# Cross-attention, rotary sigmoid self-attention and routed expert MLP over 32 tiles

A Trainium2 kernel in raw Bass, and a series of changes to it. Each change is traced through the code, then its result is given.

Five engine programs run side by side, ordered only by semaphores. `tiles` drives 34 passes over 32 tiles of 128 rows: pass i does most of the cross-attention of tile i, a middle stage for tile i - 1 that runs up to the sigmoids of the second attention, and the rest of that attention, routing and sending for tile i - 2. Most short products go through one PSUM buffer, `shared`, and the tensor engine's `turn` waits for the reader of the previous product before it writes the next one there. Afterwards eight experts are handled in order: the tensor engine transposes the rows and multiplies into `hps` and `ops_`, which lie in `score`, the scalar engine fills `hid`, and the vector engine evacuates `disp`, `eo` and the final rows.

## The inputs

The reference program's inputs, by name, type and shape:

~~~text
x: float32 [128, 32, 256]
ctx_1024: float32 [128, 257, 256]
L0_xattn_Wq: float32 [256, 256]
L0_xattn_bq: float32 [256]
L0_xattn_Wk: float32 [256, 256]
L0_xattn_bk: float32 [256]
L0_xattn_Wv: float32 [256, 256]
L0_xattn_bv: float32 [256]
L0_xattn_Wo: float32 [256, 256]
L0_xattn_bo: float32 [256]
L0_attn_q_w: float32 [256, 256]
L0_attn_q_b: float32 [256]
L0_attn_k_w: float32 [256, 256]
L0_attn_k_b: float32 [256]
L0_attn_v_w: float32 [256, 256]
L0_attn_v_b: float32 [256]
L0_attn_o_w: float32 [256, 256]
L0_attn_o_b: float32 [256]
L0_attn_qn_scale: float32 [256]
L0_attn_kn_scale: float32 [256]
L0_ffn_gate_w: float32 [256, 8]
L0_ffn_gate_b: float32 [8]
L0_ffn_w1: float32 [8, 256, 1024]
L0_ffn_b1: float32 [8, 1024]
L0_ffn_w2: float32 [8, 1024, 256]
L0_ffn_b2: float32 [8, 256]
~~~

## The kernel

This version passes the check below. Parts that the changes do not touch are left out, as marked.

~~~python
from contextlib import ExitStack
import numpy as np
import concourse.bass as bass
from concourse import mybir
F32 = mybir.dt.float32
BF16 = mybir.dt.bfloat16
I32 = mybir.dt.int32
ALU = mybir.AluOpType
ACT = mybir.ActivationFunctionType
AX = mybir.AxisListType
P = 128
B, L, D = 128, 32, 256
S = 257
SM = 256
H, HD = 16, 16
C = D // P
TB = P // L
T = B * L // P
HH = H // C
MT = H * L // P
E, CAP, F = 8, 160, 1024
FT = F // P
CR = CAP - P
ROW = 2 * D + 2
SCALE = 1.0 / np.sqrt(HD)
CONST = {}
# ... lines 27 to 31 left out
NCONST = _at
# ... lines 33 to 35 left out
    def put(name, v):
        t[:, CONST[name][0]:CONST[name][1]] = v
# ... lines 38 to 55 left out
def floor0(count):
    return max(count, 0) if isinstance(count, int) else count
def build(nc, a, out):
    ctx = ExitStack()
    with ctx:
        def sb(name, shape, dt=F32):
            return ctx.enter_context(nc.sbuf_tensor(name, shape, dt))
        def ps(name, shape, dt=F32):
            return ctx.enter_context(nc.psum_tensor(name, shape, dt))
        def sem(name):
            return ctx.enter_context(nc.semaphore(name))
        slots = nc.dram_tensor("slots", (E * CAP, ROW), F32, kind="Internal").ap()
# ... lines 68 to 126 left out
        sh_pair = shared[:, :].rearrange("p (c g n) -> p c g n", c=C, g=2)
        names = """const_in weights_in w_done bf_consts scaled zeroed klast_done vlast_done last_ps_free last_ps
            xq_in xr_in xn_stat xn_pow xn_done qt_ps xnT_done q_ps qT_done qbd_in
            k_done k_evac klast_cp v_done v_evac s_done max_done exp_done rsum_done norm_done plast_done
            pt_done pta_evac ptb_evac pv_done ll_ps ext_step att_done
            xrb_done o1_ps x1_step x1_done x1_pow y1_done sq_done rms_step rrms_done x1b_done y1t_ps y1T_done
            qk_ps qk_done qkc_done qks_done rope_done v2_ps v2_done qkt_ps qkT_done qbd2_in s2_ps sig_done
            sm_ps sm_step ssum_done pv2_ps ext2_step att2_done o2_ps x2_step x2_done x2_pow y2_done x2_out
            y2t_ps y2T_done g_ps route_step logit_done ex_done oh_done cum_ps pos_step cum_read seen_done pos_done
            slot_step slot_done sent slots_init slots_zero away_done top_done att_tmp
            ra_in0 ra_in1 w1_in0 w1_in1 ffb_in dt_ps dt_evac h_ps hid_done eo_ps eo_done et_ps fin_done fin_out0 fin_out1
            settled""".split()
        s = {n: sem(n) for n in names}
        ctx_in = [sem("ctx_in0"), sem("ctx_in1")]
        block = ctx.enter_context(nc.Block())
        def settle(eng):
            eng.sem_inc(s["settled"], 1)
        def tiles(*, loop, body):
            body(0)
            body(1)
            with loop(2, T - 1) as i:
                body(i)
            body(T - 1)
            body(T)
            body(T + 1)
        def stages(i):
            if not isinstance(i, int):
                return True, True, True, True
            return i <= T - 2, i <= T - 1, 1 <= i <= T, 2 <= i
        @block.sync
        def _(sp):
            sp.dma_start(const[:, :], a["const"]).then_inc(s["const_in"], 16)
            for dst, src in ((wk, "Wk"), (wq, "Wq"), (wv, "Wv"), (wo, "Wo"), (av, "v_w"), (ao, "o_w")):
                sp.dma_start(dst[:], a[src].rearrange("(c p) n -> p c n", c=C)).then_inc(s["weights_in"], 16)
            sp.dma_start(aqk[:, :, 0:D], a["q_w"].rearrange("(c p) n -> p c n", c=C)).then_inc(s["weights_in"], 16)
            sp.dma_start(aqk[:, :, D:2 * D], a["k_w"].rearrange("(c p) n -> p c n", c=C)).then_inc(s["weights_in"], 16)
            sp.dma_start(gw[:], a["gate_w"].rearrange("(c p) n -> p c n", c=C)).then_inc(s["weights_in"], 16)
            for dst, src in ((b_q, "bq"), (b_k, "bk"), (b_v, "bv"), (qn, "qn"), (kn, "kn")):
                sp.dma_start(dst[:, :], a[src].rearrange("(c p) -> p c", c=C),
# ... lines 166 to 170 left out
            def load_ctx(t, r):
                sp.wait_ge(s["v_done"], floor0(TB * t + 2 * r - 2))
                b = TB * t + 2 * r
                for c in range(C):
                    sp.dma_start(ctxT[:, r, c], a["ctxT"][c * P:(c + 1) * P, bass.ds(b, 2), :]).then_inc(ctx_in[r], 16)
            def load_x(dst, t, done):
                sp.dma_start(dst[:, :], a["x"][bass.ds(P * t, P), :]).then_inc(s[done], 16)
            def send_diag(src, dst, done):
                for h in range(HH):
                    sp.dma_start(dst(h), src(h)).then_inc(s[done], 16)
            def send_queries(t):
                sp.wait_ge(s["qT_done"], t + 1)
                settle(sp)
                sp.wait_ge(s["s_done"], floor0(2 * TB * t))
                settle(sp)
                send_diag(lambda h: qT[HD * h:HD * (h + 1), :, :].rearrange("p c (j q) -> p c j q", j=TB),
                          lambda h: qbd[HD * h:HD * (h + 1), :, :, h, :], "qbd_in")
# ... lines 188 to 192 left out
            send_queries(0)
            def body(i):
                q, xa, s1, s2 = stages(i)
                if q:
                    sp.wait_ge(s["xn_done"], i + 1)
                    load_x(xq, i + 1, "xq_in")
                    load_ctx(i + 1, 0)
                if s1 and xa:
                    sp.wait_ge(s["x1_done"], i)
                    load_x(xr, i, "xr_in")
                if q:
                    load_ctx(i + 1, 1)
                if s2:
                    sp.wait_ge(s["x2_done"], i - 1)
                    sp.dma_start(out[bass.ds(P * (i - 2), P), :], row[:, D:2 * D]).then_inc(s["x2_out"], 16)
                if q:
                    send_queries(i + 1)
                if s1:
                    sp.wait_ge(s["qkT_done"], i)
                    send_diag(lambda h: qkT[HD * h:HD * (h + 1), 0:C, :],
                              lambda h: qbd2[HD * h:HD * (h + 1), :, h, :], "qbd2_in")
            tiles(loop=sp.Fori, body=body)
            sp.wait_ge(s["sent"], 16 * T)
            def load_rows(e, r):
                sp.dma_start(ra[:, r, :], slots[bass.ds(CAP * e, P), :]).then_inc(s[f"ra_in{r}"], 16)
                sp.dma_start(rb[:, r, :], slots[bass.ds(CAP * e + P, CR), :]).then_inc(s[f"ra_in{r}"], 16)
            def load_expert(e, r):
                sp.dma_start(w1[:, r], a["w1"][bass.ds(e, 1), :, :].rearrange("a (c p) f -> p (a c) f", c=C)
                             ).then_inc(s[f"w1_in{r}"], 16)
                sp.dma_start(w2[:, r], a["w2"][bass.ds(e, 1), :, :].rearrange("a (t p) d -> p (a t) d", t=FT)
                             ).then_inc(s[f"w1_in{r}"], 16)
# ... lines 224 to 236 left out
        def _(pe):
# ... lines 238 to 246 left out
            def transpose_queries(t):
                pe.wait_ge(s["xn_done"], t + 1)
                for c in range(C):
                    last = nc.tensor.transpose(sh_c[:, c], xn[:, c * P:(c + 1) * P], k["ident"])
                last.then_inc(s["qt_ps"], 1)
            def project_queries(t):
                pe.wait_ge(s["xnT_done"], t + 1)
                for c in range(C):
                    for n in range(C):
                        last = mm(sh_c[:, c], wq[:, n, c * P:(c + 1) * P], xnT[:, n, :], start=n == 0, stop=n == C - 1)
                last.then_inc(s["q_ps"], 1)
# ... lines 258 to 286 left out
            def b_slot(j):
                return j % 2
# ... lines 289 to 298 left out
            def weighted_values(t, j):
# ... lines 300 to 311 left out
                last.then_inc(s["pv_done"], 1)
            def last_probs(t):
                pe.wait_ge(s["plast_done"], TB * (t + 1))
                for c in range(C):
                    for g in range(2):
                        last = mm(sh_c[:, c], k["spread"][:, g * P:(g + 1) * P],
                                  plast[:, 2 * c + g, :, :].rearrange("p j q -> p (j q)"), start=g == 0, stop=g == 1)
                last.then_inc(s["ll_ps"], 1)
            def project_out(x, w, ready, t, done):
                pe.wait_ge(s[ready], t + 1)
                for c in range(C):
                    last = mm(shared[:, 0:D], x[:, c, :], w[:, c, :], start=c == 0, stop=c == C - 1)
                last.then_inc(s[done], 1)
            def transpose_rows(x, ready, t, done):
                pe.wait_ge(s[ready], t + 1)
                for c in range(C):
                    last = nc.tensor.transpose(sh_c[:, c], x[:, c * P:(c + 1) * P], k["ident"])
                last.then_inc(s[done], 1)
            def project_qk(t):
                pe.wait_ge(s["y1T_done"], t + 1)
                pe.wait_ge(s["scaled"], 2 * C)
                for c in range(C):
                    last = mm(shared[:, :], y1T[:, c, :], aqk[:, c, :], start=c == 0, stop=c == C - 1)
                last.then_inc(s["qk_ps"], 1)
            def transpose_qk(t):
                pe.wait_ge(s["rope_done"], t + 1)
                for c in range(2 * C):
                    last = nc.tensor.transpose(shared[:, c * P:(c + 1) * P], qk[:, c * P:(c + 1) * P], k["ident"])
                last.then_inc(s["qkt_ps"], 1)
            def scores2(t):
                pe.wait_ge(s["qbd2_in"], 16 * HH * (t + 1))
                for c in range(C):
                    for j in range(TB):
                        last = mm(shared[32 * j:32 * j + 32, c * D:(c + 1) * D], qkT[:, C + c, 32 * j:32 * j + 32],
                                  qbd2[:, c, :, 32 * j:32 * j + 32], start=True, stop=True)
                last.then_inc(s["s2_ps"], 1)
            def weight_sums(t):
                pe.wait_ge(s["sig_done"], TB * (t + 1))
                for c in range(C):
                    for g in range(4):
                        last = mm(shared[32 * g:32 * g + 32, c * D:(c + 1) * D], k["ones"][:, 0:32],
                                  wbd[:, 8 * c + 2 * g:8 * c + 2 * g + 2, :].rearrange("p h n -> p (h n)"),
                                  start=True, stop=True)
                last.then_inc(s["sm_ps"], 1)
            def weighted_values2(t):
                pe.wait_ge(s["v2_done"], t + 1)
                for c in range(C):
                    for g in range(4):
                        last = mm(shared[32 * g:32 * g + 32, c * D:(c + 1) * D], v2[:, c * P + 32 * g:c * P + 32 * g + 32],
                                  wbd[:, 8 * c + 2 * g:8 * c + 2 * g + 2, :].rearrange("p h n -> p (h n)"),
                                  start=True, stop=True)
                last.then_inc(s["pv2_ps"], 1)
            def gate(t):
                pe.wait_ge(s["y2T_done"], t + 1)
                for c in range(C):
                    last = mm(shared[:, 0:E], y2T[:, c, :], gw[:, c, :], start=c == 0, stop=c == C - 1)
                last.then_inc(s["g_ps"], 1)
            def positions(t):
                pe.wait_ge(s["oh_done"], t + 1)
                pe.wait_ge(s["seen_done"], t + 1)
                pe.wait_ge(s["bf_consts"], 2)
                mm(shared[:, 0:E], tri_bf[:, :], oh[:, :], start=True, stop=False)
                mm(shared[:, 0:E], ones_bf[:, :], seen[:, :], start=False, stop=True).then_inc(s["cum_ps"], 1)
            reader = ["vlast_done", 1]
            def turn(sem_name, count):
                pe.wait_ge(s[reader[0]], reader[1])
                reader[:] = sem_name, count
            turn("xnT_done", 1)
            transpose_queries(0)
            turn("qT_done", 1)
            project_queries(0)
            keys(0, 0)
            values(0, 0)
            def body(i):
                q, xa, s1, s2 = stages(i)
                t1, t2 = i - 1, i - 2
                if not isinstance(i, int):
                    reader[:] = "sig_done", TB * (i - 1)
                for j in range(TB):
                    ahead = xa and (j < TB - 1 or q)
                    ta, ja = (i, j + 1) if j < TB - 1 else (i + 1, 0)
                    if xa:
                        scores(i, j)
                    if j == 0 and s1:
                        turn("att_tmp", t1 + 1)
                        last_probs(t1)
                    if j == 1 and q:
                        turn("qT_done", i + 2)
                        project_queries(i + 1)
                    if j == 2 and s1:
                        turn("qk_done", t1 + 1)
                        project_qk(t1)
                    if j == 3 and s2:
                        turn("logit_done", t2 + 1)
                        gate(t2)
                    if ahead:
# ... lines 408 to 450 left out
            turn("dt_evac", 0)
            def expert(i, r):
                e = 2 * i + r
                pe.wait_ge(s[f"ra_in{r}"], 32 * (i + 1))
                pe.wait_ge(s["dt_evac"], e)
                for c in range(C):
                    nc.tensor.transpose(dps[:, c, 0:P], ra[:, r, c * P:(c + 1) * P], k["ident"])
                    last = nc.tensor.transpose(dps[:, c, P:CAP], rb[:, r, c * P:(c + 1) * P],
                                               k["ident"][0:CR, 0:CR])
                last.then_inc(s["dt_ps"], 1)
                pe.wait_ge(s["dt_evac"], e + 1)
                pe.wait_ge(s[f"w1_in{r}"], 32 * (i + 1))
                for f in range(FT):
                    if f % 3 == 0:
                        pe.wait_ge(s["hid_done"], floor0(FT * (e - 1) + min(f + 3, FT)))
                    for c in range(C):
                        last = mm(hps[f // 3][:, f % 3, :], w1[:, r, c, f * P:(f + 1) * P], disp[:, c, :],
                                  start=c == 0, stop=c == C - 1)
                    if f % 3 == 2 or f == FT - 1:
                        last.then_inc(s["h_ps"], 1)
                pe.wait_ge(s["eo_done"], e)
                for c in range(C):
                    for f in range(FT):
                        if c == 0:
                            pe.wait_ge(s["hid_done"], FT * e + f + 1)
                        last = mm(ops_[:, c, :], w2[:, r, f, c * P:(c + 1) * P], hid[:, f, :],
                                  start=f == 0, stop=f == FT - 1)
                last.then_inc(s["eo_ps"], 1)
                last = None
                pe.wait_ge(s["eo_done"], e + 1)
                pe.wait_ge(s["fin_done"], e)
                for c in range(C):
                    nc.tensor.transpose(kps[:, 0, c * P:(c + 1) * P], eo[:, c, 0:P], k["ident"])
                    last = nc.tensor.transpose(vps[0:CR, 0, c * P:(c + 1) * P], eo[:, c, P:CAP], k["ident"])
                last.then_inc(s["et_ps"], 1)
            expert(0, 0)
            expert(0, 1)
            with pe.Fori(1, E // 2) as i:
                expert(i, 0)
                expert(i, 1)
        @block.scalar
        def _(act):
            af = nc.scalar.activation
            for r in range(2):
                act.dma_start(w1[:, r], a["w1"][r, :, :].rearrange("(c p) f -> p c f", c=C)).then_inc(s[f"w1_in{r}"], 16)
                act.dma_start(w2[:, r], a["w2"][r, :, :].rearrange("(t p) d -> p t d", t=FT)).then_inc(s[f"w1_in{r}"], 16)
            act.dma_start(b1[:], a["b1"].rearrange("e (t p) -> p e t", t=FT),
                          allow_slow_non_contiguous=True).then_inc(s["ffb_in"], 16)
            act.dma_start(b2[:], a["b2"].rearrange("e (c p) -> p e c", c=C),
                          allow_slow_non_contiguous=True).then_inc(s["ffb_in"], 16)
            act.wait_ge(s["weights_in"], 16 * 21)
            act.wait_ge(s["last_ps"], 1)
            for c in range(C):
                last = af(klast[:, c, :], shared[:, c * P:(c + 1) * P], ACT.Identity, bias=b_k[:, c:c + 1], scale=1.0)
            last.then_inc(s["klast_done"], 1)
            def copy_rows(dst, src, ready, t, done):
                act.wait_ge(s[ready], t + 1)
                af(dst, src, ACT.Copy).then_inc(s[done], 1)
            def queries(t):
                act.wait_ge(s["q_ps"], t + 1)
                act.wait_ge(s["qbd_in"], 16 * HH * t)
                for c in range(C):
                    last = af(qT[:, c, :], sh_c[:, c], ACT.Identity, bias=b_q[:, c:c + 1], scale=1.0)
                last.then_inc(s["qT_done"], 1)
            def exps(t, j):
                b = TB * t + j
                act.wait_ge(s["plast_done"], b)
                for c in range(C):
                    act.wait_ge(s["max_done"], 2 * b + c + 1)
                    for g in range(2):
                        m = 2 * c + g
                        last = af(prob[:, m, :], score[:, m, 0:S], ACT.Exp, bias=nmx[:, m:m + 1], scale=1.0,
                                  accum_out=esum[:, m:m + 1])
                    last.then_inc(s["exp_done"], 1)
            def keys(t, j):
                b = TB * t + j
                act.wait_ge(s["k_done"], b + 1)
                act.wait_ge(s["s_done"], floor0(2 * (b - 1)))
                for c in range(C):
                    last = af(kT[:, j % 2, c, 0:SM], kps[:, c, :], ACT.Identity, bias=b_k[:, c:c + 1], scale=1.0)
                last.then_inc(s["k_evac"], 1)
            def values(t, j):
                b = TB * t + j
                act.wait_ge(s["v_done"], b + 1)
                act.wait_ge(s["pv_done"], floor0(b - 1))
                af(vv[:, j % 2], vps[:, :, :], ACT.Copy).then_inc(s["v_evac"], 1)
            def probsT(t, j):
                b = TB * t + j
                act.wait_ge(s["pt_done"], 2 * b + 2)
                af(probT[:, 1, :, :].rearrange("p n x -> p (n x)"), score[:, 2, :], ACT.Copy).then_inc(s["ptb_evac"], 1)
            def squares(t):
                act.wait_ge(s["y1_done"], t + 1)
                act.wait_ge(s["rms_step"], t)
                af(sq[:, :], y1[:, :], ACT.Square, scale=float(1 / np.sqrt(D)), accum_out=msq[:, 0:1]).then_inc(s["sq_done"], 1)
            def sigmoids(t):
                act.wait_ge(s["s2_ps"], t + 1)
                act.wait_ge(s["zeroed"], 3)
                for j in range(TB):
                    af(wbd[32 * j:32 * j + 32, :, 32 * j:32 * j + 32],
                       shared[32 * j:32 * j + 32, :].rearrange("p (h q) -> p h q", h=H), ACT.Sigmoid,
                       scale=float(SCALE)).then_inc(s["sig_done"], 1)
            def gate_exp(t):
                act.wait_ge(s["logit_done"], t + 1)
                act.wait_ge(s["route_step"], floor0(5 * t))
                af(ex[:, :], logit[:, :], ACT.Exp, bias=nlm[:, 0:1], scale=1.0, accum_out=se[:, 0:1]).then_inc(s["ex_done"], 1)
            copy_rows(xnT[:, :, :], sh_c, "qt_ps", 0, "xnT_done")
            queries(0)
            keys(0, 0)
            values(0, 0)
            def body(i):
                q, xa, s1, s2 = stages(i)
                t1, t2 = i - 1, i - 2
                for j in range(TB):
                    ahead = xa and (j < TB - 1 or q)
                    ta, ja = (i, j + 1) if j < TB - 1 else (i + 1, 0)
                    if xa:
                        exps(i, j)
                    if j == 1 and q:
                        queries(i + 1)
                    if ahead:
                        keys(ta, ja)
                    if j == 1 and s1:
                        squares(t1)
                        copy_rows(y1T[:, :, :], sh_c, "y1t_ps", t1, "y1T_done")
                    if j == 3 and s2:
                        gate_exp(t2)
                    if j == 3 and s1:
                        act.wait_ge(s["qbd2_in"], 16 * HH * t1)
                        copy_rows(qkT[:, :, :].rearrange("p c n -> p (c n)"), shared[:, :], "qkt_ps", t1, "qkT_done")
                    if ahead:
                        values(ta, ja)
                    if xa:
                        probsT(i, j)
                    if j == 0 and q:
                        copy_rows(xnT[:, :, :], sh_c, "qt_ps", i + 1, "xnT_done")
                    if j == 2 and s2:
                        copy_rows(y2T[:, :, :], sh_c, "y2t_ps", t2, "y2T_done")
                    if j == 3 and s1:
                        sigmoids(t1)
            tiles(loop=act.Fori, body=body)
            hps = [score[:, m, 0:3 * CAP].rearrange("p (f n) -> p f n", f=3) for m in range(3)]
            act.wait_ge(s["ffb_in"], 32)
            with act.Fori(0, E) as e:
                act.wait_ge(s["eo_ps"], e)
                for f in range(FT):
                    if f % 3 == 0:
                        act.wait_ge(s["h_ps"], 3 * e + f // 3 + 1)
                    af(hid[:, f, :], hps[f // 3][:, f % 3, :], ACT.Gelu_apprx_tanh,
                       bias=b1[:, bass.ds(e, 1), f:f + 1].rearrange("p a b -> p (a b)"), scale=1.0).then_inc(s["hid_done"], 1)
        @block.vector
        def _(dve):
            v = nc.vector
            v.memset(qbd[:], 0.0).then_inc(s["zeroed"], 1)
            v.memset(qbd2[:], 0.0).then_inc(s["zeroed"], 1)
            v.memset(wbd[:], 0.0).then_inc(s["zeroed"], 1)
            v.memset(seen[:, :], 0.0).then_inc(s["seen_done"], 1)
            v.memset(row[:, :], 0.0).then_inc(s["slots_init"], 1)
            dve.wait_ge(s["const_in"], 16)
            v.tensor_copy(tri_bf[:, :], k["tri"]).then_inc(s["bf_consts"], 1)
            v.tensor_copy(ones_bf[:, :], k["ones"]).then_inc(s["bf_consts"], 1)
            dve.wait_ge(s["slots_init"], 1)
            v.tensor_copy(row[:, 2 * D + 1:ROW], k["sentinel"]).then_inc(s["slots_init"], 1)
            dve.wait_ge(s["weights_in"], 16 * 21)
            for c in range(C):
                v.tensor_scalar(aqk[:, c, 0:D], aqk[:, c, 0:D], qn[:, c:c + 1], None, ALU.mult).then_inc(s["scaled"], 1)
                v.tensor_scalar(aqk[:, c, D:2 * D], aqk[:, c, D:2 * D], kn[:, c:c + 1], None, ALU.mult).then_inc(s["scaled"], 1)
            dve.wait_ge(s["klast_done"], 1)
            v.tensor_copy(vlast[:, :, :, :].rearrange("p t c j -> p c t j"),
                          shared[:, C * P:2 * C * P].rearrange("p (c t j) -> p c t j", c=C, j=TB)).then_inc(s["vlast_done"], 1)
            def norm_stats(x, n, step, base):
                v.bn_stats(stat[n][:, :], x).then_inc(s[step], 1)
                dve.wait_ge(s[step], base + 1)
                settle(dve)
                v.bn_aggr(mv[n][:, :], stat[n][:, :]).then_inc(s[step], 1)
                dve.wait_ge(s[step], base + 2)
            def norm_x(t):
                dve.wait_ge(s["xq_in"], 16 * (t + 1))
                norm_stats(xq[:, :], "q", "xn_stat", 3 * t)
                dve.wait_ge(s["xn_pow"], t)
                v.tensor_scalar(ve["q"][:, :], mv["q"][:, 1:2], 1e-5, None, ALU.add).then_inc(s["xn_stat"], 1)
            def norm_x_apply(t):
                dve.wait_ge(s["xn_pow"], t + 1)
                dve.wait_ge(s["qt_ps"], t)
                v.tensor_scalar(xn[:, :], xq[:, :], mv["q"][:, 0:1], rstd["q"][:, 0:1], ALU.subtract, ALU.mult
                                ).then_inc(s["xn_done"], 1)
            def maxima(t, j):
                b = TB * t + j
                for c in range(C):
                    dve.wait_ge(s["s_done"], 2 * b + c + 1)
                    v.tensor_reduce(nmx[:, 2 * c:2 * c + 2], score[:, 2 * c:2 * c + 2, 0:S], AX.X, ALU.max, negate=True
                                    ).then_inc(s["max_done"], 1)
# ... lines 642 to 651 left out
            def probsT(t, j):
                b = TB * t + j
                dve.wait_ge(s["pt_done"], 2 * b + 1)
                v.tensor_copy(probT[:, 0, :, :].rearrange("p n x -> p (n x)"), score[:, 0, :]).then_inc(s["pta_evac"], 1)
            def extract(t):
                dve.wait_ge(s["pv_done"], TB * (t + 1))
                v.tensor_scalar(att[:, :, :], gather[:, :, 0, :], k["even"], None, ALU.mult).then_inc(s["ext_step"], 1)
                dve.wait_ge(s["ext_step"], 2 * t + 1)
                v.scalar_tensor_tensor(att[:, :, :], gather[:, :, 1, :], k["odd"], att[:, :, :], ALU.mult, ALU.add
                                       ).then_inc(s["ext_step"], 1)
                dve.wait_ge(s["ll_ps"], t + 1)
                v.tensor_tensor(alast[:, :, :].rearrange("p c (j q) -> p (c j) q", j=TB),
                                shared[:, 0:C * P].rearrange("p (x q) -> p x q", q=L),
                                vlast[:, bass.ds(t, 1), :, :].rearrange("p a c j -> p (a c j)").unsqueeze(2)
                                .to_broadcast([P, C * TB, L]), ALU.mult).then_inc(s["att_tmp"], 1)
                dve.wait_ge(s["att_tmp"], t + 1)
                dve.wait_ge(s["ext_step"], 2 * t + 2)
                for c in range(C):
                    last = v.scalar_tensor_tensor(att[:, c, :], alast[:, c, :], b_v[:, c:c + 1], att[:, c, :],
                                                  ALU.add, ALU.add)
                last.then_inc(s["att_done"], 1)
            def residual1(t):
                dve.wait_ge(s["o1_ps"], t + 1)
                dve.wait_ge(s["xrb_done"], t + 1)
                dve.wait_ge(s["x1b_done"], t)
                v.tensor_tensor(x1[:, :], shared[:, 0:D], xr[:, :], ALU.add).then_inc(s["x1_step"], 1)
                dve.wait_ge(s["x1_step"], 3 * t + 1)
                norm_stats_1(t)
            def norm_stats_1(t):
                v.bn_stats(stat["1"][:, :], x1[:, :]).then_inc(s["x1_step"], 1)
                dve.wait_ge(s["x1_step"], 3 * t + 2)
                settle(dve)
                v.bn_aggr(mv["1"][:, :], stat["1"][:, :]).then_inc(s["x1_step"], 1)
                dve.wait_ge(s["x1_step"], 3 * t + 3)
                v.tensor_scalar(ve["1"][:, :], mv["1"][:, 1:2], 1e-5, None, ALU.add).then_inc(s["x1_done"], 1)
            def norm1(t):
                dve.wait_ge(s["x1_pow"], t + 1)
                v.tensor_scalar(y1[:, :], x1[:, :], mv["1"][:, 0:1], rstd["1"][:, 0:1], ALU.subtract, ALU.mult
                                ).then_inc(s["y1_done"], 1)
            def evac_qk(t):
                dve.wait_ge(s["qk_ps"], t + 1)
                dve.wait_ge(s["rrms_done"], t + 1)
                v.scalar_tensor_tensor(qk[:, :], shared[:, :], rrms[:, 0:1], r_qk[:, :], ALU.mult, ALU.add
                                       ).then_inc(s["qk_done"], 1)
                dve.wait_ge(s["qk_done"], t + 1)
                v.tensor_tensor(qkc[:, :].rearrange("p (h d) -> p h d", d=HD), qk[:, :].rearrange("p (h d) -> p h d", d=HD),
                                k["cos"].unsqueeze(1).to_broadcast([P, 2 * H, HD]), ALU.mult).then_inc(s["qkc_done"], 1)
            def evac_v2(t):
                dve.wait_ge(s["v2_ps"], t + 1)
                v.tensor_tensor(v2[:, :], shared[:, 0:D], r_v2[:, :], ALU.add).then_inc(s["v2_done"], 1)
            def sums2(t):
                dve.wait_ge(s["sm_ps"], t + 1)
                v.tensor_scalar(ssum[:, :, :], sh_pair[:, :, 0, :], k["even"], 1e-8, ALU.mult, ALU.add).then_inc(s["sm_step"], 1)
                dve.wait_ge(s["sm_step"], 2 * t + 1)
                v.scalar_tensor_tensor(ssum[:, :, :], sh_pair[:, :, 1, :], k["odd"], ssum[:, :, :], ALU.mult, ALU.add
                                       ).then_inc(s["sm_step"], 1)
                dve.wait_ge(s["sm_step"], 2 * t + 2)
                v.reciprocal(ssum[:, :, :], ssum[:, :, :]).then_inc(s["ssum_done"], 1)
            def extract2(t):
                dve.wait_ge(s["pv2_ps"], t + 1)
                v.tensor_scalar(att2[:, :, :], sh_pair[:, :, 0, :], k["even"], None, ALU.mult).then_inc(s["ext2_step"], 1)
                dve.wait_ge(s["ext2_step"], 2 * t + 1)
                v.scalar_tensor_tensor(att2[:, :, :], sh_pair[:, :, 1, :], k["odd"], att2[:, :, :], ALU.mult, ALU.add
# ... lines 715 to 718 left out
            def residual2(t):
# ... lines 720 to 724 left out
                v.bn_stats(stat["2"][:, :], row[:, D:2 * D]).then_inc(s["x2_step"], 1)
                dve.wait_ge(s["x2_step"], 3 * t + 2)
                settle(dve)
                v.bn_aggr(mv["2"][:, :], stat["2"][:, :]).then_inc(s["x2_step"], 1)
                dve.wait_ge(s["x2_step"], 3 * t + 3)
                v.tensor_scalar(ve["2"][:, :], mv["2"][:, 1:2], 1e-5, None, ALU.add).then_inc(s["x2_done"], 1)
            def norm2(t):
                dve.wait_ge(s["x2_pow"], t + 1)
                v.tensor_scalar(row[:, 0:D], row[:, D:2 * D], mv["2"][:, 0:1], rstd["2"][:, 0:1], ALU.subtract, ALU.mult
                                ).then_inc(s["y2_done"], 1)
            def logits(t):
                dve.wait_ge(s["g_ps"], t + 1)
                v.tensor_tensor(logit[:, :], shared[:, 0:E], r_g[:, :], ALU.add).then_inc(s["route_step"], 1)
                dve.wait_ge(s["route_step"], 5 * t + 1)
                v.tensor_reduce(nlm[:, :], logit[:, :], AX.X, ALU.max, negate=True).then_inc(s["logit_done"], 1)
            def choose(t):
                dve.wait_ge(s["ex_done"], t + 1)
# ... lines 742 to 744 left out
                dve.wait_ge(s["route_step"], 5 * t + 3)
                v.tensor_reduce(row[:, 2 * D:2 * D + 1], pr[:, :], AX.X, ALU.max).then_inc(s["route_step"], 1)
                dve.wait_ge(s["route_step"], 5 * t + 4)
                v.scalar_tensor_tensor(eqr[:, :], pr[:, :], row[:, 2 * D:2 * D + 1], k["rank"], ALU.is_equal, ALU.mult
# ... lines 749 to 754 left out
            def position(t):
                dve.wait_ge(s["cum_ps"], t + 1)
                dve.wait_ge(s["oh_done"], t + 1)
                v.tensor_tensor(cumoh[:, :], shared[:, 0:E], oh[:, :], ALU.mult).then_inc(s["cum_read"], 1)
                v.tensor_tensor(seen[:, :], seen[:, :], oh[:, :], ALU.add).then_inc(s["seen_done"], 1)
                dve.wait_ge(s["cum_read"], t + 1)
                v.tensor_reduce(pos[:, :], cumoh[:, :], AX.X, ALU.add).then_inc(s["pos_done"], 1)
            norm_x(0)
            norm_x_apply(0)
            def body(i):
                q, xa, s1, s2 = stages(i)
                t1, t2 = i - 1, i - 2
                for j in range(TB):
                    if xa:
                        maxima(i, j)
                        normalise(i, j)
                    if j == 0:
                        if s1:
                            extract(t1)
                        if q:
                            norm_x(i + 1)
                        if s2:
                            sums2(t2)
                        if s1:
                            residual1(t1)
                        if q:
                            norm_x_apply(i + 1)
                    if j == 1 and s1:
                        norm1(t1)
                    if j == 1 and s2:
                        extract2(t2)
                    if j == 2:
                        if s1:
                            evac_qk(t1)
                        if s2:
                            residual2(t2)
                        if s1:
                            evac_v2(t1)
                    if j == 3 and s2:
                        logits(t2)
                        choose(t2)
                        position(t2)
                    if xa:
                        probsT(i, j)
                    if j == 2 and s2:
                        norm2(t2)
            tiles(loop=dve.Fori, body=body)
            dps = shared[:, 0:C * CAP]
            ops_ = score[:, 3, 0:C * CAP].rearrange("p (c n) -> p c n", c=C)
            def expert(i, r):
                e = 2 * i + r
                dve.wait_ge(s["dt_ps"], e + 1)
                v.tensor_copy(disp[:, :, :].rearrange("p c n -> p (c n)"), dps).then_inc(s["dt_evac"], 1)
                dve.wait_ge(s["eo_ps"], e + 1)
                for c in range(C):
                    last = v.tensor_scalar(eo[:, c, :], ops_[:, c, :], b2_of(e, c), None, ALU.add)
                last.then_inc(s["eo_done"], 1)
                dve.wait_ge(s["et_ps"], e + 1)
                dve.wait_ge(s[f"fin_out{r}"], 32 * i)
                v.scalar_tensor_tensor(fa[:, r, :], kps[:, 0, :], ra[:, r, 2 * D:2 * D + 1], ra[:, r, D:2 * D],
                                       ALU.mult, ALU.add)
                v.scalar_tensor_tensor(fb[:, r, :], vps[0:CR, 0, :], rb[:, r, 2 * D:2 * D + 1], rb[:, r, D:2 * D],
                                       ALU.mult, ALU.add).then_inc(s["fin_done"], 1)
            def b2_of(e, c):
                return b2[:, bass.ds(e, 1), c:c + 1].rearrange("p a b -> p (a b)")
            dve.wait_ge(s["ffb_in"], 32)
            with dve.Fori(0, E // 2) as i:
                for r in range(2):
                    expert(i, r)
        @block.gpsimd
        def _(pool):
            g = nc.gpsimd
            def power(n, ready, count, t, done):
                pool.wait_ge(s[ready], count)
                g.tensor_tensor(rstd[n][:, :], ve[n][:, :], k["mhalf"], ALU.pow).then_inc(s[done], 1)
            def last_key(t, j):
                b = TB * t + j
                pool.wait_ge(s["s_done"], floor0(2 * (b - 1)))
                g.tensor_copy(kT[:, j % 2, :, SM:S], klast[:, :, bass.ds(b, 1)]).then_inc(s["klast_cp"], 1)
            def last_prob(t, j):
                b = TB * t + j
                pool.wait_ge(s["norm_done"], 2 * b + 2)
                if j == 0:
                    pool.wait_ge(s["ll_ps"], t)
                g.tensor_tensor(plast[:, :, j, :], k["diag"].unsqueeze(1).to_broadcast([P, MT, L]),
                                prob[:, :, SM:S].to_broadcast([P, MT, L]), ALU.mult).then_inc(s["plast_done"], 1)
            def residual_bias(t):
                pool.wait_ge(s["xr_in"], 16 * (t + 1))
                g.tensor_tensor(xr[:, :], xr[:, :], r_o[:, :], ALU.add).then_inc(s["xrb_done"], 1)
            def rms(t):
                pool.wait_ge(s["sq_done"], t + 1)
                settle(pool)
                g.tensor_scalar(mse[:, :], msq[:, :], 1e-8, None, ALU.add).then_inc(s["rms_step"], 1)
                pool.wait_ge(s["rms_step"], t + 1)
                g.tensor_tensor(rrms[:, :], mse[:, :], k["mhalf"], ALU.pow).then_inc(s["rrms_done"], 1)
            def rope_sin(t):
                pool.wait_ge(s["qk_done"], t + 1)
                for o in range(2):
                    last = g.tensor_tensor(
# ... lines 854 to 858 left out
            def rope_add(t):
                pool.wait_ge(s["qkc_done"], t + 1)
                pool.wait_ge(s["qks_done"], t + 1)
                g.tensor_tensor(qk[:, :], qkc[:, :], qks[:, :], ALU.add).then_inc(s["rope_done"], 1)
            def residual_bias2(t):
                pool.wait_ge(s["y1_done"], t + 1)
                pool.wait_ge(s["x2_step"], floor0(3 * (t - 1) + 1))
                g.tensor_tensor(x1b[:, :], x1[:, :], r_o2[:, :], ALU.add).then_inc(s["x1b_done"], 1)
            def slot_numbers(t):
# ... lines 868 to 874 left out
                settle(pool)
                g.tensor_copy(row[:, 2 * D + 1:ROW].bitcast(I32), token[:, :]).then_inc(s["slot_step"], 1)
                g.tensor_tensor(slot[:, :], first[:, :], pos[:, :], ALU.add).then_inc(s["slot_step"], 1)
                pool.wait_ge(s["slot_step"], 7 * t + 4)
# ... lines 879 to 891 left out
            def send(t):
                pool.wait_ge(s["y2_done"], t + 1)
                settle(pool)
                g.indirect_dma_start(out=slots, out_offset=bass.IndirectOffsetOnAxis(sloti[:, 0:1], 0), in_=row[:, :],
                                     in_offset=None, bounds_check=E * CAP - 1, oob_is_err=False).then_inc(s["sent"], 16)
# ... lines 897 to 899 left out
            for n in range(E * CAP // P):
                pool.dma_start(slots[n * P:(n + 1) * P, :], row[:, :]).then_inc(s["slots_zero"], 16)
            power("q", "xn_stat", 3, 0, "xn_pow")
            pool.wait_ge(s["klast_done"], 1)
            last_key(0, 0)
            pool.wait_ge(s["slots_zero"], 16 * (E * CAP // P))
            def body(i):
                q, xa, s1, s2 = stages(i)
                t1, t2 = i - 1, i - 2
                for j in range(TB):
                    if xa and (j < TB - 1 or q):
                        last_key(*((i, j + 1) if j < TB - 1 else (i + 1, 0)))
                    if j == 0 and s1:
                        residual_bias(t1)
                    if j == 2 and s1:
                        rope_sin(t1)
                        rope_add(t1)
                    if xa:
                        last_prob(i, j)
                    if j == 0:
                        if q:
                            power("q", "xn_stat", 3 * (i + 2), i + 1, "xn_pow")
                        if s1:
                            power("1", "x1_done", t1 + 1, t1, "x1_pow")
                    if j == 1 and s1:
                        rms(t1)
                    if j == 2 and s2:
                        power("2", "x2_done", t2 + 1, t2, "x2_pow")
                    if j == 3 and s1:
                        residual_bias2(t1)
                    if j == 3 and s2:
                        slot_numbers(t2)
                        send(t2)
# ... lines 933 to 942 left out
def kernel(x, ctx_1024, L0_xattn_Wq, L0_xattn_bq, L0_xattn_Wk, L0_xattn_bk, L0_xattn_Wv, L0_xattn_bv, L0_xattn_Wo,
# ... lines 944 to 961 left out
    aps = {n: nc.dram_tensor("in_" + n, v.shape, mybir.dt.from_np(v.dtype), kind="ExternalInput").ap()
           for n, v in arrays.items()}
    out = nc.dram_tensor("out", (B * L, D), F32, kind="ExternalOutput").ap()
# ... lines 965 to 968 left out
~~~

## The check

Each version is built for the chip and then run in the instruction-level simulator with its race detector on. The run must end, and the outputs must be finite and agree with the reference within bounds. A version can fail by a data race (a PSUM bank conflict among them), a semaphore race, a deadlock, NaN or inf, wrong values, a read of memory that it has not written, or a refusal by the build. The simulator fills memory that was never written with NaN and refuses most reads of bytes that still belong to an earlier tile.

## Change 1, to the kernel above

~~~diff
--- before.py
+++ after.py
@@ -142,9 +142,9 @@
         def settle(eng):
             eng.sem_inc(s["settled"], 1)
         def tiles(*, loop, body):
-            body(0)
-            body(1)
-            with loop(2, T - 1) as i:
+            for i in range(3):
+                body(i)
+            with loop(3, T - 1) as i:
                 body(i)
             body(T - 1)
             body(T)
@@ -818,7 +818,9 @@
             def b2_of(e, c):
                 return b2[:, bass.ds(e, 1), c:c + 1].rearrange("p a b -> p (a b)")
             dve.wait_ge(s["ffb_in"], 32)
-            with dve.Fori(0, E // 2) as i:
+            for r in range(2):
+                expert(0, r)
+            with dve.Fori(1, E // 2) as i:
                 for r in range(2):
                     expert(i, r)
         @block.gpsimd
~~~

The change makes `tiles` trace three passes before its loop, which now starts at 3, and traces the vector engine's first pair of `expert` calls ahead of its loop. Two things are to be checked: whether the `reader` carried into `body(2)` names the last reader of `shared`, and whether the vector engine's `expert` keeps counts that match the tensor engine's when `i` is a plain 0.

In `body(2)` the test `if not isinstance(i, int)` is false, so `reader` keeps what the last `turn` of `body(1)` stored. `stages(1)` has no `s2`, so the vector engine skips `logits`, `choose` and `position` at j = 3, and the last read of `shared` in that pass is the scalar engine's closing call `sigmoids(0)`. Its product, `scores2(0)`, needs `qbd2_in` at 128, which is sent only after `qkT_done`, so it follows `transpose_qk(0)`. `turn` stores the reader of the product it precedes. Four increments bring `sig_done` to 4, the pair that the looped line gives for i = 2; for i = 3 it gives 8, reached by `sigmoids(1)` in `body(2)`. The passes number 3 + 28 + 3 = 34, as before.

The vector engine's `expert(0, r)` has e = r, like the tensor engine's `expert(0, 0)` and `expert(0, 1)`. It waits for `dt_ps`, `eo_ps` and `et_ps` at 1 and 2, each raised once per expert, and for `fin_out0` and `fin_out1` at 0. `bass.ds(e, 1)` takes a plain integer. The loop from 1 serves experts 2 to 7, so every expert is handled once with its own counts.

Verdict: it passes the check.

Result: the version passed the check.

## Change 2, to the kernel above

This one passes the check and is taken as given; a later change starts from it.

~~~diff
--- before.py
+++ after.py
@@ -502,7 +502,7 @@
             act.wait_ge(s["last_ps"], 1)
             for c in range(C):
                 last = af(klast[:, c, :], shared[:, c * P:(c + 1) * P], ACT.Identity, bias=b_k[:, c:c + 1], scale=1.0)
-            last.then_inc(s["klast_done"], 1)
+            last.then_inc(s["klast_done"], 1 + T)
             def copy_rows(dst, src, ready, t, done):
                 act.wait_ge(s[ready], t + 1)
                 af(dst, src, ACT.Copy).then_inc(s[done], 1)
~~~

## Change 3, on top of change 2

~~~diff
--- before.py
+++ after.py
@@ -372,11 +372,13 @@
                 pe.wait_ge(s["bf_consts"], 2)
                 mm(shared[:, 0:E], tri_bf[:, :], oh[:, :], start=True, stop=False)
                 mm(shared[:, 0:E], ones_bf[:, :], seen[:, :], start=False, stop=True).then_inc(s["cum_ps"], 1)
-            reader = ["vlast_done", 1]
+            reader = ["klast_done", 1 + T]
             def turn(sem_name, count):
                 pe.wait_ge(s[reader[0]], reader[1])
                 reader[:] = sem_name, count
+            pe.wait_ge(s["vlast_done"], 1)
             turn("xnT_done", 1)
+            reader[:] = "xnT_done", 1
             transpose_queries(0)
             turn("qT_done", 1)
             project_queries(0)
@@ -466,8 +468,7 @@
                     for c in range(C):
                         last = mm(hps[f // 3][:, f % 3, :], w1[:, r, c, f * P:(f + 1) * P], disp[:, c, :],
                                   start=c == 0, stop=c == C - 1)
-                    if f % 3 == 2 or f == FT - 1:
-                        last.then_inc(s["h_ps"], 1)
+                    last.then_inc(s["h_ps"], 1)
                 pe.wait_ge(s["eo_done"], e)
                 for c in range(C):
                     for f in range(FT):
@@ -593,8 +594,7 @@
             with act.Fori(0, E) as e:
                 act.wait_ge(s["eo_ps"], e)
                 for f in range(FT):
-                    if f % 3 == 0:
-                        act.wait_ge(s["h_ps"], 3 * e + f // 3 + 1)
+                    act.wait_ge(s["h_ps"], FT * e + f + 1)
                     af(hid[:, f, :], hps[f // 3][:, f % 3, :], ACT.Gelu_apprx_tanh,
                        bias=b1[:, bass.ds(e, 1), f:f + 1].rearrange("p a b -> p (a b)"), scale=1.0).then_inc(s["hid_done"], 1)
         @block.vector
@@ -614,7 +614,7 @@
             for c in range(C):
                 v.tensor_scalar(aqk[:, c, 0:D], aqk[:, c, 0:D], qn[:, c:c + 1], None, ALU.mult).then_inc(s["scaled"], 1)
                 v.tensor_scalar(aqk[:, c, D:2 * D], aqk[:, c, D:2 * D], kn[:, c:c + 1], None, ALU.mult).then_inc(s["scaled"], 1)
-            dve.wait_ge(s["klast_done"], 1)
+            dve.wait_ge(s["last_ps"], 1)
             v.tensor_copy(vlast[:, :, :, :].rearrange("p t c j -> p c t j"),
                           shared[:, C * P:2 * C * P].rearrange("p (c t j) -> p c t j", c=C, j=TB)).then_inc(s["vlast_done"], 1)
             def norm_stats(x, n, step, base):
~~~

The change starts the tensor engine's turns from `klast_done` beside a `vlast_done` wait, lets the `vlast` copy wait on `last_ps`, and signals `h_ps` once per `f`. Two things are to be checked: whether the `klast` and `vlast` evacuations may read `shared` without an order between them, and whether matmuls into one `hps` bank may run while the scalar engine reads an earlier slice of it.

The scalar engine waits for `last_ps` at 1 and reads columns 0 to 255 of `shared` into `klast`. The vector engine now also waits for `last_ps` at 1 and reads columns 256 to 511 into `vlast`, where its wait used to be for `klast_done`. Neither waits for the other, so one increment of `last_ps` releases both. `shared` has 512 fp32 columns, 2,048 bytes per partition, which is one bank, and both reads cover all 128 partitions. The Trainium skill's page "PSUM — Partial Sum Buffer" states that two engines may not access one bank in one quadrant at once, two reads and disjoint columns included. This is a race, and on a chip the reads can return wrong data. The tensor engine's waits for `klast_done` at 33 and `vlast_done` at 1 only hold back its own later write.

The second place is a fault too. With `h_ps` raised after each f, the scalar engine may read slice 0 of `hps[0]` while matmuls for f = 1 and 2 write that bank. That lies in the expert phase, after all 34 passes; the `klast` and `vlast` reads come before the first pass and collide first.

Verdict: it fails with a data race.

Result: the version failed with a data race.

~~~text
PsumBankConflict: PSUM bank conflict (core 0): Activation READ(shared) and the earlier DVE READ(shared) both use PSUM bank 6, partitions 0-31, and nothing orders them: the earlier instruction is DVE instruction #13 and engine Activation is only synchronized with DVE instructions through #0. Two engines may not access one 2048-byte PSUM bank within the same 32-partition quadrant at the same time, reads included and whether or not their bytes overlap (here partitions 0-127 on DVE and 0-127 on Activation): the bank is one single-ported RAM per partition and the hardware does not arbitrate. On trn2 the NEFF runs to completion and NRT reports TRAINIUM_NC_ERROR_TYPE_PSUM_COLLISION (NRT_EXEC_COMPLETED_WITH_ERR, code 1004), a colliding read can return corrupted data and a colliding Activation or DVE write is mostly dropped; measured for every pairing of a PE write, an Activation read or write and a DVE read or write in one block, clean across quadrants and across banks. Order the two with a semaphore wait, or put them on different banks. (neuron-cc's scheduler fences such pairs, in a pass concourse does not run; Tile serializes the accesses to each PSUM bank.)
[cut]
~~~

## Change 4, to the kernel above

~~~diff
--- before.py
+++ after.py
@@ -590,13 +590,16 @@
             tiles(loop=act.Fori, body=body)
             hps = [score[:, m, 0:3 * CAP].rearrange("p (f n) -> p f n", f=3) for m in range(3)]
             act.wait_ge(s["ffb_in"], 32)
-            with act.Fori(0, E) as e:
+            def hidden(e):
                 act.wait_ge(s["eo_ps"], e)
                 for f in range(FT):
                     if f % 3 == 0:
                         act.wait_ge(s["h_ps"], 3 * e + f // 3 + 1)
                     af(hid[:, f, :], hps[f // 3][:, f % 3, :], ACT.Gelu_apprx_tanh,
                        bias=b1[:, bass.ds(e, 1), f:f + 1].rearrange("p a b -> p (a b)"), scale=1.0).then_inc(s["hid_done"], 1)
+            hidden(0)
+            with act.Fori(1, E) as e:
+                hidden(e)
         @block.vector
         def _(dve):
             v = nc.vector
@@ -818,7 +821,9 @@
             def b2_of(e, c):
                 return b2[:, bass.ds(e, 1), c:c + 1].rearrange("p a b -> p (a b)")
             dve.wait_ge(s["ffb_in"], 32)
-            with dve.Fori(0, E // 2) as i:
+            for r in range(2):
+                expert(0, r)
+            with dve.Fori(1, E // 2) as i:
                 for r in range(2):
                     expert(i, r)
         @block.gpsimd
~~~

The change moves the scalar engine's expert work into `hidden`, calls it for expert 0 and then in a loop from 1, and likewise traces the vector engine's first two experts ahead of its loop. Two things are to be checked: whether the waits on `h_ps` and `eo_ps` keep their counts across the split, and whether the slices of `b1` and `b2` are right for a plain integer expert.

The tensor engine raises `h_ps` at f = 2, 5 and 7, three times per expert. `hidden(0)` waits for `3 * e + f // 3 + 1` = 1, 2 and 3; the loop from 1 to 7 continues with 4 to 6 and so on to 24. `eo_ps` rises once per expert, after the last matmul that reads `hid`. `hidden(0)` asks for 0, and `hidden(e)` asks for e, so `hid` is rewritten only after expert e - 1 has used it. Calls for 0 and for 1 to 7 give eight experts and 64 increments of `hid_done`, the highest count the tensor engine awaits. On the vector engine `expert(0, 0)` and `expert(0, 1)` have e = 0 and 1 and wait for `dt_ps`, `eo_ps` and `et_ps` at e + 1; the loop from 1 gives e = 2 to 7.

The bias of `hidden(0)` is `b1[:, bass.ds(e, 1), f:f + 1]` with e = 0, one expert's column that `rearrange` folds to one value per partition. `b2_of(e, c)` does the same with e = 0 or 1. Integers in `bass.ds` are already used: `extract` is traced with t = 0 and takes `bass.ds(t, 1)`.

Verdict: it passes the check.

Result: the version passed the check.

## Change 5, on top of change 1

~~~diff
--- before.py
+++ after.py
@@ -386,7 +386,27 @@
                 q, xa, s1, s2 = stages(i)
                 t1, t2 = i - 1, i - 2
                 if not isinstance(i, int):
-                    reader[:] = "sig_done", TB * (i - 1)
+                    reader[:] = "cum_read", i - 2
+                between = {
+                    (0, 0): s1 and (lambda: (turn("att_tmp", t1 + 1), last_probs(t1))),
+                    (0, 1): s2 and (lambda: (turn("smin_done", t2 + 1), scores2(t2))),
+                    (0, 2): s1 and (lambda: (turn("x1_step", 3 * t1 + 1), project_out(att, wo, "att_done", t1, "o1_ps"))),
+                    (0, 3): q and (lambda: (turn("xnT_done", i + 2), transpose_queries(i + 1))),
+                    (1, 0): q and (lambda: (turn("qT_done", i + 2), project_queries(i + 1))),
+                    (1, 1): s1 and (lambda: (turn("y1T_done", t1 + 1), transpose_rows(y1, "y1_done", t1, "y1t_ps"))),
+                    (1, 2): s2 and (lambda: (turn("sm_step", 2 * (t2 + 1)), weight_sums(t2))),
+                    (1, 3): s2 and (lambda: (turn("ext2_step", 2 * (t2 + 1)), weighted_values2(t2))),
+                    (2, 0): s1 and (lambda: (turn("qk_done", t1 + 1), project_qk(t1))),
+                    (2, 1): s1 and (lambda: (turn("v2_done", t1 + 1), project_out(y1T, av, "y1T_done", t1, "v2_ps"))),
+                    (2, 2): s2 and (lambda: (turn("x2_step", 3 * t2 + 1), project_out(att2, ao, "att2_done", t2, "o2_ps"))),
+                    (3, 0): s2 and (lambda: (turn("y2T_done", t2 + 1), transpose_rows(row, "y2_done", t2, "y2t_ps"))),
+                    (3, 1): s2 and (lambda: (turn("logit_done", t2 + 1), gate(t2))),
+                    (3, 2): s1 and (lambda: (turn("qkT_done", t1 + 1), transpose_qk(t1))),
+                    (3, 3): s2 and (lambda: (turn("cum_read", t2 + 1), positions(t2))),
+                }
+                def short(j, place):
+                    if between.get((j, place)):
+                        between[j, place]()
                 for j in range(TB):
                     ahead = xa and (j < TB - 1 or q)
                     ta, ja = (i, j + 1) if j < TB - 1 else (i + 1, 0)
@@ -818,9 +838,7 @@
             def b2_of(e, c):
                 return b2[:, bass.ds(e, 1), c:c + 1].rearrange("p a b -> p (a b)")
             dve.wait_ge(s["ffb_in"], 32)
-            for r in range(2):
-                expert(0, r)
-            with dve.Fori(1, E // 2) as i:
+            with dve.Fori(0, E // 2) as i:
                 for r in range(2):
                     expert(i, r)
         @block.gpsimd
~~~

The change sets `reader` in the looped body to `cum_read` at `i - 2`, defines `between` and `short` there, and returns the vector engine's expert loop to start at 0. Two things are to be checked: whether `cum_read` at `i - 2` covers the last reader of `shared` in the preceding pass, and whether every semaphore that the executed turns name is declared in `names`.

In the version it starts from, the looped body sets `reader` to `sig_done` at `TB * (i - 1)`: the last product of pass i - 1 is `scores2(i - 2)`, and its reader is `sigmoids(i - 2)`, the scalar engine's closing call at j = 3. The new pair is `cum_read` at i - 2, which the vector engine's `position(i - 3)` raises for an earlier product.

Take i = 3. `cum_read` is 1 once `position(0)` has multiplied, whether or not `sigmoids(1)` has run. At j = 0 `turn("att_tmp", t1 + 1)` passes on it and `last_probs(2)` writes columns 0 to 255 of `shared`. Its other wait, `plast_done` at 12, goes back through the normalised probabilities to `exps(2, 3)`, which the scalar engine issues before `sigmoids(1)`. So nothing orders the matmuls of `last_probs` against the sigmoid that reads all 512 columns of that bank. Tensor engine write and scalar engine read collide there.

`smin_done` is missing from `names`, but it stands only in a lambda of `between`. The diff adds no call of `short`, so no such lookup is made. The turns printed in the `for j` loop of `body` name `att_tmp`, `qT_done`, `qk_done` and `logit_done`, all declared. The race alone decides.

Verdict: it fails with a data race.

Result: the version failed with a data race.

~~~text
PsumBankConflict: PSUM bank conflict (core 0): Activation READ(shared) and the earlier PE WRITE(shared) both use PSUM bank 6, partitions 0-31, and nothing orders them: the earlier instruction is PE instruction #552 and engine Activation is only synchronized with PE instructions through #544. Two engines may not access one 2048-byte PSUM bank within the same 32-partition quadrant at the same time, reads included and whether or not their bytes overlap (here partitions 0-127 on PE and 0-31 on Activation): the bank is one single-ported RAM per partition and the hardware does not arbitrate. On trn2 the NEFF runs to completion and NRT reports TRAINIUM_NC_ERROR_TYPE_PSUM_COLLISION (NRT_EXEC_COMPLETED_WITH_ERR, code 1004), a colliding read can return corrupted data and a colliding Activation or DVE write is mostly dropped; measured for every pairing of a PE write, an Activation read or write and a DVE read or write in one block, clean across quadrants and across banks. Order the two with a semaphore wait, or put them on different banks. (neuron-cc's scheduler fences such pairs, in a pass concourse does not run; Tile serializes the accesses to each PSUM bank.)
[cut]
~~~
